# A change to a kernel

A Trainium2 kernel in raw Bass. Each change is traced through the code before it is run; then its result is given, and at the end why.

## The inputs

The reference program's inputs, by name, type and shape:

~~~text
x: float32 [1, 256, 512]
ctx_1024: float32 [1, 25088, 512]
L0_xattn_Wq_c: float32 [512, 512]
L0_xattn_bq_c: float32 [512]
L0_xattn_Wk_s: float32 [512, 512]
L0_xattn_bk_s: float32 [512]
L0_xattn_Wv_s: float32 [512, 512]
L0_xattn_bv_s: float32 [512]
L0_xattn_Wq_s: float32 [512, 512]
L0_xattn_bq_s: float32 [512]
L0_xattn_Wk_c: float32 [512, 512]
L0_xattn_bk_c: float32 [512]
L0_xattn_Wv_c: float32 [512, 512]
L0_xattn_bv_c: float32 [512]
L0_xattn_Wg: float32 [512, 1024]
L0_xattn_bg: float32 [512]
L0_attn_Wq: float32 [512, 1024]
L0_attn_bq: float32 [1024]
L0_attn_Wk: float32 [512, 1024]
L0_attn_bk: float32 [1024]
L0_attn_Wv: float32 [512, 1024]
L0_attn_bv: float32 [1024]
L0_attn_Wo: float32 [1024, 512]
L0_ffn_gate_w: float32 [512, 32]
L0_ffn_shared_gate_w: float32 [512, 1024]
L0_ffn_shared_up_w: float32 [512, 1024]
L0_ffn_shared_down_w: float32 [1024, 512]
L0_ffn_routed_gate_w: float32 [32, 512, 1024]
L0_ffn_routed_up_w: float32 [32, 512, 1024]
L0_ffn_routed_down_w: float32 [32, 1024, 512]
~~~

## The kernel

This version passes the check below. Parts that the changes do not touch are left out, as marked.

~~~python
import concourse.bass as bass
from concourse import mybir
from contextlib import ExitStack
F32 = mybir.dt.float32
F32R = mybir.dt.float32r
BF16 = mybir.dt.bfloat16
I32 = mybir.dt.int32
ACT = mybir.ActivationFunctionType
ALU = mybir.AluOpType
AX_X = mybir.AxisListType.X
P = 128
D = 512
NQ = 256
NK = 25088
HC = D // P
QT = NQ // P
BLK = 512
NB = NK // BLK
NS = NB // 2
Q = 32
G = P // Q
KT = BLK // P
NSEL = 2 * NQ
NH = 16
DK = 64
DA = NH * DK
AC = DA // P
HB = 4
SB = 3
E = 32
FI = 1024
IC = FI // P
SLOT = 32
OV = NQ // SLOT - 1
RING = 2
NR = 8
NSH = 12
JG = P // SLOT
GW = FI // JG
XSCALE = float(D) ** -0.5
ASCALE = float(DK) ** -0.5
EPS = 1e-5
LOWEST = -3.0e38
MASKED = -1.0e30
assert NB * BLK == NK and NB % 2 == 1 and NS % 2 == 0 and (E - NSH) % RING == 0 and NSEL == HC * P
class Chain:
    def __init__(self, eng, sem):
        self.eng, self.sem, self.n, self.i, self.per = eng, sem, 0, None, 0
    def __call__(self, ins):
        self.n += 1
        ins.then_inc(self.sem, 1)
        self.eng.wait_ge(self.sem, self.n if self.i is None else self.i * self.per + self.n)
    def enter(self, i, per):
        self.i, self.per, self.mark = i, per, self.n
    def leave(self, trips):
        assert self.n - self.mark == self.per, self.n - self.mark
        self.n, self.i = self.mark + self.per * trips, None
def perceiver_layer(nc, a):
    with ExitStack() as ctx:
        LOW = 16512
        RINGB = 81888
        WB = D * FI * 4 // P
        def at(name, shape, dt, offset):
            return nc.alloc_sbuf_tensor_at(name, shape, dt, offset=offset)
        cursor = [LOW]
        def place(name, shape, dt=F32):
            size = 4 if dt in (F32, F32R, I32) else 2
            for s in shape[1:]:
                size *= s
            t = at(name, shape, dt, cursor[0])
            cursor[0] += (size + 31) // 32 * 32
            assert cursor[0] <= RINGB, (name, cursor[0])
            return t
        ident = place("ident", [P, P])
        identb = place("identb", [P, P], BF16)
        maskb = place("maskb", [P, P], BF16)
        ones = place("ones", [P, P])
        upper = place("upper", [P, P])
        iota32i = place("iota32i", [P, SLOT], I32)
        iota32 = place("iota32", [P, SLOT])
        slot_tab_i = place("slot_tab_i", [P, E + OV], I32)
        slot_tab = place("slot_tab", [P, E + OV])
        x = place("x", [P, QT, D])
        cols = place("cols", [P, 32])
        st = place("st", [P, 116])
        w_router = place("w_router", [P, HC, E])
        small = cursor[0]
        acc = place("acc", [P, QT, D])
        pt_hi = place("pt_hi", [P, 2, QT * KT, P], F32R)
        q_hi = place("q_hi", [P, HC, NQ], F32R)
        q_lo = place("q_lo", [P, HC, NQ], F32R)
        s2c = place("s2c", [P, QT, D])
        s2c_t = place("s2c_t", [P, HC, NQ])
        w_gate2 = place("w_gate2", [P, HC, D])
        acc_t = at("acc_t", [P, HC, NQ], F32, small + 4096)
        c2s = at("c2s", [P, QT, D], F32, small + 16384)
        c2s_t = at("c2s_t", [P, HC, NQ], F32, small + 36864)
        gate = at("gate", [P, QT, D], F32, small)
        an = at("an", [P, QT, D], F32, small + 8192)
        a_t = at("a_t", [P, HC, NQ], F32, small + 12288)
        q_t = at("q_t", [P, AC, NQ], F32, small)
        o_t = at("o_t", [P, AC, NQ], F32, small)
        k_t = at("k_t", [P, AC, NQ], F32, small + 24576)
        va = at("va", [P, QT, DA], F32, small + 32768)
        rows = at("rows", [P, 5 * D], F32, small + 40960)
        patt = at("patt", [P, HB, 384], F32, small + 40960)
        patt_t = at("patt_t", [P, HB, 384], F32, small + 51200)
        assert small + 51200 + HB * 384 * 4 <= RINGB
        cursor[0] = small
        y = place("y", [P, QT, D])
        y_t = place("y_t", [P, HC, NQ])
        low_at = cursor[0]
        cursor[0] = low_at + 2 * WB
        h_t = place("h_t", [P, 2, NQ])
        slot_row = place("slot_row", [P, NQ])
        xg = place("xg", [P, HC, SLOT])
        gsel = place("gsel", [P, QT, SLOT])
        sg = place("sg", [P, GW])
        hh = place("hh", [P, GW])
        hh_t = place("hh_t", [P, IC, SLOT])
        dd = place("dd", [P, D])
        scat_at = cursor[0]
        scat = place("scat", [P, NQ])
        slot_rep = at("slot_rep", [P, QT, P], F32, scat_at)
        cmp = place("cmp", [P, E, OV])
        eo_i = place("eo_i", [P, 8], I32)
        logits = place("logits", [P, QT, E])
        onehot = place("onehot", [P, QT, E])
        scaled_hot = place("scaled_hot", [P, QT, E])
        ahead = place("ahead", [P, QT, E])
        more_hot = place("more_hot", [P, QT, SLOT])
        iota_m = place("iota_m", [P, E])
        counts, extra, before, upto0, upto1 = (place(n, [P, E])[:, :] for n in
                                               ("counts", "extra", "before", "upto0", "upto1"))
        pre = [upto0, upto1]
        thr = place("thr", [P, OV])[:, :]
        eo = place("eo", [P, OV + 1])[:, :]
        tsel = place("tsel", [P, QT, OV])[:, :, :]
        tok = place("tok", [P, 10 * QT])
        maxlog, tscale, eidm, rank, passes, tile_no, rem, is_more, s_first, s_more = (
            tok[:, k * QT:(k + 1) * QT] for k in range(10))
        kb = HC * BLK * 4
        ctt = [at(f"ctt{k}", [P, HC, BLK], F32, RINGB + k * kb) for k in range(2)]
        ctt_lo = [at(f"ctt_lo{k}", [P, HC, BLK], F32R, RINGB + k * kb) for k in range(2)]
        ctt_hi = [at(f"ctt_hi{k}", [P, HC, BLK], F32R, RINGB + (2 + k) * kb) for k in range(2)]
        nat = [at(f"nat{k}", [P, KT, D], F32, RINGB + (4 + k) * kb) for k in range(2)]
        nat_lo = [at(f"nat_lo{k}", [P, KT, D], F32R, RINGB + (4 + k) * kb) for k in range(2)]
        nat_hi = [at(f"nat_hi{k}", [P, KT, D], F32R, RINGB + (6 + k) * kb) for k in range(2)]
        end_nat = at("end_nat", [P, KT, D], F32, RINGB + kb)
        end_nat_lo = at("end_nat_lo", [P, KT, D], F32R, RINGB + kb)
        end_nat_hi = at("end_nat_hi", [P, KT, D], F32R, RINGB + 3 * kb)
        pexp = at("pexp", [P, 2, QT * KT, P], F32, RINGB + 8 * kb)
        turned = at("turned", [P, G, 2, QT * KT, Q], F32, RINGB + 9 * kb)
        end_pt_hi = at("end_pt_hi", [P, QT * KT, P], F32R, RINGB + 9 * kb)
        end_pt_lo = at("end_pt_lo", [P, QT * KT, P], F32R, RINGB + 9 * kb + 4096)
        pt = at("pt", [P, G, 2, QT * KT, Q], F32, RINGB + 10 * kb)
        pt_lo = at("pt_lo", [P, 2, QT * KT, P], F32R, RINGB + 11 * kb)
        xn = at("xn", [P, QT, D], F32, RINGB + 10 * kb)
        c_t = at("c_t", [P, HC, NQ], F32, small + 20480)
        bias2 = at("bias2", [P, NQ], F32, small + 24576)
        bqs_rep = at("bqs_rep", [P, HC, P], F32, small + 25600)
        o = RINGB + 11 * kb
        qc_t = at("qc_t", [P, HC, NQ], F32, o)
        kc_t = at("kc_t", [P, HC, NQ], F32, o + 4096)
        o = RINGB + 12 * kb
        sc2 = at("sc2", [P, 4, NQ], F32, o)
        pavg = at("pavg", [P, QT, NQ], F32, o + 4096)
        pavg_t = at("pavg_t", [P, QT, NQ], F32, o + 6144)
        o = RINGB + 13 * kb
        kq_t = at("kq_t", [P, HC, NQ], F32, o)
        vc = at("vc", [P, QT, D], F32, o + 4096)
        o = RINGB + 12 * kb
        w_qc, w_ks, w_kc, w_qs, w_vc, sel_t = (at(n, [P, HC, D], F32, o + k * kb) for k, n in
                                              enumerate(("w_qc", "w_ks", "w_kc", "w_qs", "w_vc", "sel_t")))
        w_vs = at("w_vs", [P, HC, D], F32, RINGB)
        w_gate1 = at("w_gate1", [P, HC, D], F32, RINGB + 2 * kb)
        w_q = at("w_q", [P, HC, DA], F32, RINGB + 2 * 3 * WB)
        w_k = at("w_k", [P, HC, DA], F32, RINGB + (2 * 3 + 1) * WB)
        w_v = at("w_v", [P, HC, DA], F32, RINGB + (2 * 3 + 2) * WB)
        w_o = at("w_o", [P, AC, D], F32, RINGB + 2 * 3 * WB)
        wg_shared = at("wg_shared", [P, HC, FI], F32, RINGB)
        wu_shared = at("wu_shared", [P, HC, FI], F32, RINGB + WB)
        wd_shared = at("wd_shared", [P, IC, D], F32, RINGB + 2 * WB)
        tile_at = [RINGB + 3 * WB, RINGB + 4 * WB, RINGB + 5 * WB, low_at, RINGB + 7 * WB, RINGB + 8 * WB, low_at + WB, RINGB + 6 * WB]
        wide = [at(f"wide{p}", [P, HC, FI], F32, tile_at[p]) for p in range(NR)]
        deep = [at(f"deep{p}", [P, IC, D], F32, tile_at[p]) for p in range(NR)]
        ring_homes = [(0, 1, 2), (7, 4, 5)]
        ps = ctx.enter_context(nc.psum_tensor("ps", [P, 8, 512], F32))
        def bank(k, n=1):
            return ps[:, k, :] if n == 1 else ps[:, k:k + n, :]
        b_qc, b_kc, b_ks, b_qs = cols[:, 0:4], cols[:, 4:8], cols[:, 8:12], cols[:, 12:16]
        b_q, b_k = cols[:, 16:24], cols[:, 24:32]
        r_vc, r_vs, r_g, r_v = rows[:, 0:D], rows[:, D:2 * D], rows[:, 2 * D:3 * D], rows[:, 3 * D:5 * D]
        names = """
        x_loaded0 x_loaded1 cols_loaded rows_loaded wqc_loaded wks_loaded wkc_loaded wqs_loaded wvc_loaded sel_loaded
        wg2_loaded wg1_loaded wvs_loaded nat_loaded0 nat_loaded1 ctt_loaded0 ctt_loaded1 end_nat_loaded strips_stored pt_loaded watt_loaded wo_loaded
        gsh_loaded ush_loaded dsh_loaded
        tile_loaded0 tile_loaded1 tile_loaded2 tile_loaded3 tile_loaded4 tile_loaded5 tile_loaded6 tile_loaded7
        wr_loaded out_stored
        identb_made ident_made consts_made pool_step dve_step act_step
        var_ready sd_ready
        xn_ready ct_in_psum ct_ready0 ct_ready1 qc_in_psum qc_ready kc_in_psum kc_ready qk_in_psum cb_in_psum
        cb_ready qhi_ready qlo_ready rep_ready bias2_in_psum bias2_ready kq_in_psum kq_ready vc_in_psum vc_ready
        sc2_in_psum sc2_taken neg2_ready p2_ready pavg_ready pavgt_in_psum pavgt_ready s2ct_in_psum s2ct_ready
        s2c_in_psum s2c_ready
        nat_hi_ready nat_lo_ready ctt_hi_ready ctt_lo_ready scores_ready bias_ready exp_ready alpha_ready
        turned_ready end_pt_in_psum pt_hi_ready pt_lo_ready products_done end_products acc_ready
        acct_in_psum acct_ready c2s_in_psum c2s_ready c2st_in_psum c2st_ready gate_in_psum z_ready
        gate_ready an_ready at_in_psum at_ready qa_in_psum qa_ready ka_in_psum ka_ready
        va_in_psum va_ready
        as_in_psum abias_ready aexp_ready aprob_ready apt_in_psum apt_ready aot_in_psum aot_ready ao_in_psum
        y_ready yt_in_psum yt_ready logits_in_psum maxlog_ready token_scale_ready onehot_ready ranks_in_psum counts_in_psum
# ... lines 213 to 217 left out
        s = {n: ctx.enter_context(nc.semaphore(n)) for n in names}
# ... lines 219 to 223 left out
        def cell(k, n=1):
            return st[:, k:k + n]
# ... lines 226 to 230 left out
        lrec, max2, neg2, sum2, rec2 = cell(42, 2), cell(44, 4), cell(48, 4), cell(52, 4), cell(80, 4)
        amax, aneg, asum, arec = ([cell(k + 2 * m, 2) for m in range(HB)] for k in (60, 68, 84, 92))
        var, sd, newt, eps = cell(76, 2), cell(78, 2), cell(58, 2), cell(26, 1)
        strips = nc.dram_tensor("strips", (P, G, 2 * QT * KT * Q), F32, kind="Internal").ap()
        block = ctx.enter_context(nc.Block())
        head_bank = [6, 7, 2]
        def turn_place(e, k):
            return (3 * e + k) % NR
        def turn_count(e, k):
            return ((3 * e + k) // NR + 1) * 16
        def turns_at(p):
            return [i for i in range(3 * NSH) if i % NR == p]
        side = [slice(h * D // 2, (h + 1) * D // 2) for h in range(2)]
        def down_bank(h):
            return 3 - h
        def piece_bank(h, t):
            return 6 + t if h == 0 else t
        def tile_view(p, k):
            return deep[p] if k == 2 else wide[p]
# ... lines 250 to 254 left out
        def chunks(w, n=P):
            return w.rearrange("(c p) n -> p c n", p=n)
        def runs(w):
            return w.rearrange("(p c) n -> p (c n)", c=HC)
        def flat(t):
            return t[:, :, :].rearrange("p c n -> p (c n)")
        def every_fourth(t, k, c):
            return t[:, k, c:D:HC]
        @block.sync
        def _(sp):
            for t in range(QT):
                sp.dma_start(x[:, t, :], a["x"].rearrange("a (t p) d -> p (a t) d", p=P)[:, t, :]).then_inc(x_loaded[t], 16)
            sp.dma_start(flat(w_qc), runs(a["w_qc_t"])).then_inc(s["wqc_loaded"], 16)
            sp.dma_start(cols[:, :], a["bias_cols"]).then_inc(s["cols_loaded"], 16)
            sp.dma_start(flat(w_kc), runs(a["w_kc_t"])).then_inc(s["wkc_loaded"], 16)
            sp.dma_start(w_ks[:, :, :], chunks(a["w_ks"])).then_inc(s["wks_loaded"], 16)
            sp.dma_start(w_qs[:, :, :], chunks(a["w_qs"])).then_inc(s["wqs_loaded"], 16)
            def load_columns(b, par):
                sp.dma_start(ctt[par][:, :, :], chunks(a["ctx_t"])[:, :, bass.ds(b * BLK, BLK)]).then_inc(ctt_loaded[par], 16)
            def load_rows(b, dst, sem):
                sp.dma_start(dst[:, :, :], a["ctx_rows"][bass.ds(b * BLK, BLK), :].rearrange("(t p) d -> p t d", p=P)
                             ).then_inc(sem, 16)
            def spread(u):
                sp.wait_ge(s["turned_ready"], u * 2 + 2)
                for g in range(G):
                    sp.dma_start(strips.rearrange("(k j) g n -> j k g n", k=G)[:, :, g, :],
                                 turned[g * Q:(g + 1) * Q, :, :, :, :].rearrange("j k h w i -> j k (h w i)")
                                 ).then_inc(s["strips_stored"], 16)
                sp.wait_ge(s["strips_stored"], u * (16 * G) + 16 * G)
                sp.dma_start(pt[:, :, :, :, :].rearrange("p g h w i -> p (g h w i)"), strips.rearrange("p g n -> p (g n)")
                             ).then_inc(s["pt_loaded"], 16)
            def pair(u, last=False):
# ... lines 287 to 289 left out
                if last:
                    load_rows(NB - 1, end_nat, s["end_nat_loaded"])
                else:
                    load_columns(u * 2 + 3, 1)
                sp.wait_ge(s["products_done"], u * 2 - 1)
                load_rows(u * 2, nat[0], nat_loaded[0])
                spread(u)
                sp.wait_ge(s["products_done"], u * 2)
                load_rows(u * 2 + 1, nat[1], nat_loaded[1])
            load_columns(0, 0)
            load_columns(1, 1)
            sp.dma_start(sel_t[:, :, :], chunks(a["sel_t"])).then_inc(s["sel_loaded"], 16)
            load_rows(0, nat[0], nat_loaded[0])
            load_rows(1, nat[1], nat_loaded[1])
            sp.dma_start(flat(w_vc), runs(a["w_vc_t"])).then_inc(s["wvc_loaded"], 16)
            sp.dma_start(rows[:, :], a["bias_rows"].partition_broadcast(P)).then_inc(s["rows_loaded"], 16)
            sp.dma_start(w_gate2[:, :, :], chunks(a["w_g_t"][D:2 * D, :])).then_inc(s["wg2_loaded"], 16)
            sp.dma_start(flat(w_router), runs(a["w_router"])).then_inc(s["wr_loaded"], 16)
            sp.wait_ge(s["scores_ready"], 1)
            load_columns(2, 0)
            sp.wait_ge(s["scores_ready"], 2)
            load_columns(3, 1)
            spread(0)
            half = HC // 2 * DA
            for u, dst, src, h in ((1, w_k, "w_k", 0), (2, w_k, "w_k", 1), (3, w_v, "w_v", 0), (4, w_v, "w_v", 1),
                                   (5, w_q, "w_q", 0), (6, w_q, "w_q", 1)):
                pair(u)
                sp.dma_start(flat(dst)[:, h * half:(h + 1) * half], runs(a[src])[:, h * half:(h + 1) * half]
                             ).then_inc(s["watt_loaded"], 16)
            with sp.Fori(7, NS - 1) as u:
                pair(u)
            pair(NS - 1, last=True)
            sp.wait_ge(s["scores_ready"], NB)
            sp.dma_start(w_vs[:, :, :], chunks(a["w_vs_t"])).then_inc(s["wvs_loaded"], 16)
            sp.dma_start(w_gate1[:, :, :], chunks(a["w_g_t"][0:D, :])).then_inc(s["wg1_loaded"], 16)
            def expert_weights(e):
                return (a["r_gate"][bass.ds(e, 1)].rearrange("a (p c) n -> p (a c n)", c=HC),
                        a["r_up"][bass.ds(e, 1)].rearrange("a (p c) n -> p (a c n)", c=HC),
                        a["r_down"][bass.ds(e, 1)].rearrange("a (p m) n -> p (a m n)", m=IC))
            tile_done = [s["gate_done"], s["up_done"], s["down_done"]]
            def load_tile(e, k, p):
                sp.dma_start(flat(tile_view(p, k)), expert_weights(e)[k]).then_inc(tile_loaded[p], 16)
            def load_turn(e, k):
                load_tile(e, k, turn_place(e, k))
            sp.wait_ge(s["end_products"], 2 * QT)
            for k in range(3):
                load_turn(0, k)
            sp.dma_start(wd_shared[:, :, :], chunks(a["s_down"])).then_inc(s["dsh_loaded"], 16)
            sp.wait_ge(s["c2s_in_psum"], QT)
            sp.dma_start(flat(wg_shared), runs(a["s_gate"])).then_inc(s["gsh_loaded"], 16)
            sp.wait_ge(s["gate_in_psum"], QT)
            sp.dma_start(flat(wu_shared), runs(a["s_up"])).then_inc(s["ush_loaded"], 16)
            sp.wait_ge(s["qa_in_psum"], AC)
            sp.dma_start(w_o[:, :, :], chunks(a["w_o"])).then_inc(s["wo_loaded"], 16)
            sp.wait_ge(s["ka_in_psum"], AC)
            load_turn(1, 1)
            sp.wait_ge(s["va_in_psum"], 4)
            load_turn(1, 0)
            load_turn(1, 2)
            sp.wait_ge(s["aot_in_psum"], AC)
            load_turn(2, 0)
            sp.wait_ge(s["ao_in_psum"], 2)
            load_turn(2, 1)
            for i in range(NR, 3 * NSH):
                e, k = i // 3, i % 3
                e_was, k_was = (i - NR) // 3, (i - NR) % 3
                sp.wait_ge(tile_done[k_was], e_was + 1)
                load_turn(e, k)
            for odd in range(RING):
                for k in range(3):
                    p = ring_homes[odd][k]
                    e_was, k_was = turns_at(p)[-1] // 3, turns_at(p)[-1] % 3
                    sp.wait_ge(tile_done[k_was], e_was + 1)
                    load_tile(NSH + odd, k, p)
            with sp.Fori(NSH // RING + 1, E // RING - 1) as g:
                for odd in range(RING):
                    for k in range(3):
                        sp.wait_ge(tile_done[k], g * RING + odd - 1)
                        load_tile(g * RING + odd, k, ring_homes[odd][k])
            for k in range(3):
                sp.wait_ge(tile_done[k], E - 3)
                load_tile(E - 2, k, ring_homes[0][k])
            for k in range(2):
                sp.wait_ge(tile_done[k], E - 2)
                load_tile(E - 1, k, ring_homes[1][k])
            sp.wait_ge(s["down_done"], E - 2)
            last_down = flat(deep[ring_homes[1][2]])
            sp.dma_start(last_down[:, 0:IC // 2 * D], expert_weights(E - 1)[2][:, 0:IC // 2 * D]).then_inc(s["last_loaded0"], 16)
            sp.dma_start(last_down[:, IC // 2 * D:], expert_weights(E - 1)[2][:, IC // 2 * D:]).then_inc(s["last_loaded1"], 16)
            sp.wait_ge(s["overflow_known"], 1)
            more = sp.value_load(eo_i[0:1, 7:8], min_val=0, max_val=OV)
            with sp.If(more > 0):
                with sp.Fori(0, OV) as o:
                    e = sp.value_load(eo_i[0:1, bass.ds(o, 1)], min_val=0, max_val=E - 1)
                    sp.wait_ge(s["down_done"], o + E)
                    g_w, u_w, d_w = expert_weights(e)
                    sp.dma_start(flat(wg_shared), g_w).then_inc(s["gsh_loaded"], 16)
                    sp.dma_start(flat(wu_shared), u_w).then_inc(s["ush_loaded"], 16)
                    sp.dma_start(flat(wd_shared), d_w).then_inc(s["dsh_loaded"], 16)
            for h in range(2):
                sp.wait_ge(s["out_ready"], h + 1)
# ... lines 391 to 415 left out
        def _(pe):
            mm = pe.matmul
            def keep_warm(n, k):
                for _ in range(n):
                    mm(ps[:, k, 0:P], identb[:, :], identb[:, :], start=True, stop=True)
            def transposes(src, dst, sem, rows_n=QT, cols_n=HC):
                for t in range(rows_n):
                    for c in range(cols_n):
                        last = pe.transpose(dst[:, c, t * P:(t + 1) * P], src[:, t, c * P:(c + 1) * P], ident[:, :])
                last.then_inc(sem, 1)
            def transpose_tile(t, src, ready, sem):
                pe.wait_ge(ready, t + 1)
                for c in range(HC):
                    last = pe.transpose(ps[:, t, c * P:(c + 1) * P], every_fourth(src, t, c), ident[:, :])
                last.then_inc(sem, 1)
            def project_tile(t, out, w, act, outs, sem=None, every=1):
                for o in outs:
                    for c in range(HC):
                        last = mm(out[:, o, t * P:(t + 1) * P], w[:, c, o * P:(o + 1) * P], act[:, c, t * P:(t + 1) * P],
                                  start=(c == 0), stop=(c == HC - 1))
                    if sem is not None and o % every == every - 1:
                        last.then_inc(sem, 1)
            def by_chunk(k, n=HC):
                return ps[:, k:k + n // 2, :].rearrange("p b (h n) -> p (b h) n", n=NQ)
            def weight_stationary(out, w, act, n_out, sem):
                for o in range(n_out):
                    for c in range(HC):
                        last = mm(out[:, o, :], w[:, c, o * P:(o + 1) * P], act[:, c, :], start=(c == 0), stop=(c == HC - 1))
                last.then_inc(sem, 1)
            def scores(b, par, banks_taken=True):
# ... lines 446 to 449 left out
                for q in range(QT):
                    for c in range(HC):
                        qh, ql = q_hi[:, c, q * P:(q + 1) * P], q_lo[:, c, q * P:(q + 1) * P]
                        o = ps[:, 2 * par + q, :]
                        mm(o, qh, ctt_hi[par][:, c, :], start=(c == 0), stop=False)
                        mm(o, qh, ctt_lo[par][:, c, :], start=False, stop=False)
                        last = mm(o, ql, ctt_hi[par][:, c, :], start=False, stop=(c == HC - 1))
                last.then_inc(s["scores_ready"], 1)
            def products(b, half, acc_bank, p_hi, p_lo, n_hi, n_lo, first, final):
                pe.wait_ge(s["nat_hi_ready"], b + 1)
                pe.wait_ge(s["nat_lo_ready"], b + 1)
                pe.wait_ge(s["pt_hi_ready"], b + 1)
                pe.wait_ge(s["pt_lo_ready"], b + 1)
                for q in range(QT):
                    for t in range(KT):
                        o, w = ps[:, acc_bank + q, :], q * KT + t
                        mm(o, p_hi[:, w, :], n_hi[:, t, :], start=(first and t == 0), stop=False)
                        mm(o, p_hi[:, w, :], n_lo[:, t, :], start=False, stop=False)
                        last = mm(o, p_lo[:, w, :], n_hi[:, t, :], start=False, stop=(final and t == KT - 1))
                last.then_inc(s["products_done"], 1)
            def pair_product(u, half):
                if half == 0:
                    pe.wait_ge(s["acc_ready"], u + 1)
                products(u * 2 + half, half, 6, pt_hi[:, half, :, :], pt_lo[:, half, :, :], nat_hi[half], nat_lo[half],
                         first=(half == 0), final=(half == 1))
            def end_transposes():
                pe.wait_ge(s["exp_ready"], NB)
                for w in range(QT * KT):
                    last = pe.transpose(ps[:, 4 + w // KT, w % KT * P:(w % KT + 1) * P], pexp[:, 0, w, :], ident[:, :])
                last.then_inc(s["end_pt_in_psum"], 1)
            pe.wait_ge(s["identb_made"], 1)
# ... lines 481 to 485 left out
            pe.wait_ge(s["wqc_loaded"], 16)
            project_tile(0, by_chunk(2), w_qc, c_t, range(HC // 2))
            transpose_tile(1, xn, s["xn_ready"], s["ct_in_psum"])
            project_tile(0, by_chunk(2), w_qc, c_t, range(HC // 2, HC))
            pe.wait_ge(s["ct_ready1"], 1)
            project_tile(1, by_chunk(2), w_qc, c_t, range(HC), s["qc_in_psum"], HC)
            pe.wait_ge(s["consts_made"], 1)
            pe.wait_ge(s["wkc_loaded"], 16)
            weight_stationary(by_chunk(4), w_kc, c_t, HC, s["kc_in_psum"])
            pe.wait_ge(s["qc_ready"], 1)
            pe.wait_ge(s["wks_loaded"], 16)
# ... lines 497 to 505 left out
            for c in range(HC):
                last = mm(ps[:, 4, 0:NQ], bqs_rep[:, c, :], kc_t[:, c, :], start=(c == 0), stop=(c == HC - 1))
            last.then_inc(s["bias2_in_psum"], 1)
            pe.wait_ge(s["qlo_ready"], 1)
# ... lines 510 to 523 left out
            for t in range(QT):
                for c in range(HC):
                    last = mm(ps[:, 4 + t, :], c_t[:, c, t * P:(t + 1) * P], w_vc[:, c, :], start=(c == 0), stop=(c == HC - 1))
            last.then_inc(s["vc_in_psum"], 1)
            scores(2, 0)
# ... lines 529 to 551 left out
            def gate2_part(t, cs):
                for c in cs:
                    last = mm(ps[:, 2 + t, :], s2c_t[:, c, t * P:(t + 1) * P], w_gate2[:, c, :],
                              start=(c == 0), stop=(t == 1 and c == HC - 1))
                return last
            def tile_products(b, q, acc_bank, p_hi, p_lo, n_hi, n_lo, first, final):
# ... lines 558 to 561 left out
                o = ps[:, acc_bank + q, :]
                for t in range(KT):
                    w = q * KT + t
                    mm(o, p_hi[:, w, :], n_hi[:, t, :], start=(first and t == 0), stop=False)
                    mm(o, p_hi[:, w, :], n_lo[:, t, :], start=False, stop=False)
                    last = mm(o, p_lo[:, w, :], n_hi[:, t, :], start=False, stop=(final and t == KT - 1))
                if final:
                    last.then_inc(s["end_products"], 1)
            def first_block(q):
                tile_products(NB - 3, q, 6, pt_hi[:, 0, :, :], pt_lo[:, 0, :, :], nat_hi[0], nat_lo[0], first=True, final=False)
            def second_block(q):
                tile_products(NB - 2, q, 6, pt_hi[:, 1, :, :], pt_lo[:, 1, :, :], nat_hi[1], nat_lo[1], first=False, final=True)
            def last_block(q):
                tile_products(NB - 1, q, 4, end_pt_hi, end_pt_lo, end_nat_hi, end_nat_lo, first=True, final=True)
            def acc_transposes(t):
                pe.wait_ge(s["acc_ready"], NS + 1 + t)
                for c in range(HC):
                    last = pe.transpose(ps[:, 6 + t, c * P:(c + 1) * P], acc[:, t, c * P:(c + 1) * P], ident[:, :])
                last.then_inc(s["acct_in_psum"], 1)
            def c2s_tile(t):
                pe.wait_ge(s["acct_ready"], t + 1)
                pe.wait_ge(s["wvs_loaded"], 16)
                for c in range(HC):
                    last = mm(ps[:, t, :], acc_t[:, c, t * P:(t + 1) * P], w_vs[:, c, :], start=(c == 0), stop=(c == HC - 1))
                last.then_inc(s["c2s_in_psum"], 1)
            def c2s_transposes(t):
                pe.wait_ge(s["c2s_ready"], t + 1)
                for c in range(HC):
                    last = pe.transpose(ps[:, 4 + t, c * P:(c + 1) * P], c2s[:, t, c * P:(c + 1) * P], ident[:, :])
                last.then_inc(s["c2st_in_psum"], 1)
            def gate1_tile(t):
                pe.wait_ge(s["c2st_ready"], t + 1)
                pe.wait_ge(s["wg1_loaded"], 16)
                for c in range(HC):
                    last = mm(ps[:, 2 + t, :], c2s_t[:, c, t * P:(t + 1) * P], w_gate1[:, c, :],
                              start=False, stop=(t == 0 and c == HC - 1))
                return last
# ... lines 599 to 611 left out
            c2s_tile(1)
            gate1_tile(0).then_inc(s["gate_in_psum"], 1)
            c2s_transposes(1)
            gate2_part(1, range(HC // 2))
            gate1_tile(1)
            transpose_tile(0, an, s["an_ready"], s["at_in_psum"])
            gate2_part(1, range(HC // 2, HC)).then_inc(s["gate_in_psum"], 1)
            v_bank = [6, 7, 3, 5]
            k_bank = [0, 0, 1, 1, 4, 4, 5, 5]
            def values(t, n):
                for c in range(HC):
                    last = mm(ps[:, v_bank[2 * t + n], :], a_t[:, c, t * P:(t + 1) * P], w_v[:, c, n * D:(n + 1) * D],
                              start=(c == 0), stop=(c == HC - 1))
                last.then_inc(s["va_in_psum"], 1)
            def keys(o):
                for c in range(HC):
                    last = mm(ps[:, k_bank[o], (o % 2) * NQ:(o % 2 + 1) * NQ], w_k[:, c, o * P:(o + 1) * P], a_t[:, c, :],
                              start=(c == 0), stop=(c == HC - 1))
                last.then_inc(s["ka_in_psum"], 1)
# ... lines 631 to 649 left out
            def pair_scores(c):
                if 2 * c + 1 >= SB:
                    pe.wait_ge(s["aexp_ready"], 2 * c + 2 - SB)
                halves = [(ps[:, head_bank[(2 * c + k) % SB], :], slice(k * DK, (k + 1) * DK)) for k in range(2)]
                for o, rows64 in halves:
                    mm(o[:, 0:P], q_t[rows64, c, 0:P], k_t[rows64, c, 0:P], start=True, stop=True)
                for o, rows64 in halves:
                    mm(o[:, P:3 * P], q_t[rows64, c, P:2 * P], k_t[rows64, c, :], start=True, stop=True)
                for o, _ in halves:
                    mm(o[:, 2 * P:3 * P], identb[:, :], maskb[:, :], start=False, stop=True, skip_group_check=True
                       ).then_inc(s["as_in_psum"], 1)
            def head_transposes(h):
                pe.wait_ge(s["aprob_ready"], h + 1)
                for k in range(3):
                    last = pe.transpose(ps[:, h % 2, k * P:(k + 1) * P], patt[:, h % HB, k * P:(k + 1) * P], ident[:, :])
                last.then_inc(s["apt_in_psum"], 1)
            def pair_products(c):
                pe.wait_ge(s["apt_ready"], 2 * c + 2)
                if c:
                    pe.wait_ge(s["aot_ready"], c)
                heads = [(ps[DK * k:DK * (k + 1), 4, :], 2 * c + k) for k in range(2)]
                for o, h in heads:
                    mm(o[:, 0:NQ], va[:, 0, h * DK:(h + 1) * DK], patt_t[:, h % HB, 0:NQ], start=True, stop=True)
                for o, h in heads:
                    last = mm(o[:, P:NQ], va[:, 1, h * DK:(h + 1) * DK], patt_t[:, h % HB, NQ:NQ + P], start=False, stop=True,
                              skip_group_check=True)
                last.then_inc(s["aot_in_psum"], 1)
            def output_part(c, t):
                pe.wait_ge(s["aot_ready"], c + 1)
                last = mm(ps[:, 3 + 2 * t, :], o_t[:, c, t * P:(t + 1) * P], w_o[:, c, :], start=(c == 0), stop=(c == AC - 1))
                if c == AC - 1:
                    last.then_inc(s["ao_in_psum"], 1)
# ... lines 682 to 727 left out
            def shared_gate(i, cs=range(HC)):
                if i:
                    pe.wait_ge(s["sh_silu_ready"], i)
                for c in cs:
                    last = mm(ps[:, 7, 0:NQ], wg_shared[:, c, i * P:(i + 1) * P], y_t[:, c, :], start=(c == 0), stop=(c == HC - 1))
                if c == HC - 1:
                    last.then_inc(s["sh_gate_in_psum"], 1)
            def shared_up(i):
                if i:
                    pe.wait_ge(s["sh_h_ready"], i)
                else:
                    pe.wait_ge(s["ush_loaded"], 16)
                for c in range(HC):
                    last = mm(ps[:, 6, 0:NQ], wu_shared[:, c, i * P:(i + 1) * P], y_t[:, c, :], start=(c == 0), stop=(c == HC - 1))
                last.then_inc(s["sh_up_in_psum"], 1)
# ... lines 743 to 751 left out
            def gather(n):
                pe.wait_ge(s["gsel_ready"], n + 1)
                for t in range(QT):
                    for j in range(JG):
                        last = mm(ps[j * SLOT:(j + 1) * SLOT, 2, 0:P], gsel[:, t, :], y[:, t, j * P:(j + 1) * P],
                                  start=(t == 0), stop=(t == QT - 1))
                last.then_inc(s["gather_in_psum"], 1)
            gather(0)
            def shared_down(i):
                pe.wait_ge(s["sh_h_ready"], i + 1)
                pe.wait_ge(s["dsh_loaded"], 16)
                for t in range(QT):
                    last = mm(ps[:, 4 + t, :], h_t[:, i % 2, t * P:(t + 1) * P], wd_shared[:, i, :], start=False, stop=True,
                              skip_group_check=True)
                if i == IC - 1:
                    last.then_inc(s["sh_down_done"], 1)
            def shared_part(kind, i):
                if kind == "gate":
                    shared_gate(i)
                elif kind == "up":
                    shared_up(i)
                else:
                    shared_down(i)
# ... lines 775 to 838 left out
            def turn_tile(n, k):
                p = turn_place(n, k)
                return tile_view(p, k), tile_loaded[p], turn_count(n, k)
# ... lines 842 to 845 left out
            def ring_expert(n, i, odd, **kw):
                def ring_tile(k):
                    p = ring_homes[odd][k]
                    return tile_view(p, k), tile_loaded[p], i * 16 + (len(turns_at(p)) + 1) * 16
                expert(n, [ring_tile(k) for k in range(3)], **kw)
# ... lines 851 to 865 left out
        def _(act):
            step = Chain(act, s["act_step"])
            def deviation(k, t0=0, t1=QT):
                act.wait_ge(s["var_ready"], k + t1 - t0)
                act.activation(sd[:, t0:t1], mv[:, 2 * t0 + 1:2 * t1:2], ACT.Sqrt, bias=eps).then_inc(s["sd_ready"], 1)
            def columns_hi(b, par, sixteens):
                act.wait_ge(ctt_loaded[par], sixteens)
                act.activation(ctt_hi[par][:, :, :], ctt[par][:, :, :], ACT.Copy).then_inc(s["ctt_hi_ready"], 1)
            def rows_hi(u, par):
                act.wait_ge(nat_loaded[par], u * 16 + 16)
                act.activation(nat_hi[par][:, :, :], nat[par][:, :, :], ACT.Copy).then_inc(s["nat_hi_ready"], 1)
            def probs_hi(u, half):
                act.wait_ge(s["pt_loaded"], u * 16 + 16)
                act.activation(pt_hi[:, half, :, :].rearrange("p w (g i) -> p w g i", g=G),
                               pt[:, :, half, :, :].rearrange("p g w i -> p w g i"), ACT.Copy).then_inc(s["pt_hi_ready"], 1)
            def exps(u, par, halves=2):
                act.wait_ge(s["bias_ready"], u + 1)
                for half in range(halves):
                    for q in range(QT):
                        last = act.activation(pexp[:, half, q * KT:(q + 1) * KT, :].rearrange("p t n -> p (t n)"),
                                              ps[:, 2 * half + q, :], ACT.Exp, bias=nbias[:, q:q + 1],
                                              accum_out=rsum[par][:, 2 * half + q:2 * half + q + 1])
                    last.then_inc(s["exp_ready"], 1)
                act.activation(alpha[par], dmax, ACT.Exp).then_inc(s["alpha_ready"], 1)
            def pair(u, par):
                columns_hi(u * 2 + 1, 1, u * 16 + 16)
                rows_hi(u - 1, 0)
                probs_hi(u - 1, 0)
                act.wait_ge(s["products_done"], u * 2 - 2)
                probs_hi(u - 1, 1)
                rows_hi(u - 1, 1)
                exps(u, par)
                columns_hi(u * 2 + 2, 0, u * 16 + 32)
            deviation(0, 0, 1)
            deviation(1, 1, 2)
            act.wait_ge(s["ct_in_psum"], 1)
            act.activation(c_t[:, :, 0:P], ps[:, 0, :].rearrange("p (c n) -> p c n", n=P), ACT.Copy).then_inc(s["ct_ready0"], 1)
            act.wait_ge(s["cols_loaded"], 16)
            columns_hi(0, 0, 16)
# ... lines 905 to 944 left out
            act.wait_ge(s["end_nat_loaded"], 16)
            act.activation(end_nat_hi[:, :, :], end_nat[:, :, :], ACT.Copy).then_inc(s["nat_hi_ready"], 1)
            act.wait_ge(s["end_pt_in_psum"], 1)
            act.activation(end_pt_hi[:, :, :].rearrange("p (q t) n -> p q (t n)", q=QT), bank(4, 2), ACT.Copy
                           ).then_inc(s["pt_hi_ready"], 1)
            def acc_columns(t):
                act.wait_ge(s["acct_in_psum"], t + 1)
                act.activation(acc_t[:, :, t * P:(t + 1) * P], ps[:, 6 + t, :].rearrange("p (c n) -> p c n", n=P), ACT.Copy
                               ).then_inc(s["acct_ready"], 1)
            def c2s_columns(t):
                act.wait_ge(s["c2st_in_psum"], t + 1)
                act.activation(c2s_t[:, :, t * P:(t + 1) * P], ps[:, 4 + t, :].rearrange("p (c n) -> p c n", n=P), ACT.Copy
                               ).then_inc(s["c2st_ready"], 1)
            def gate_tile(t):
                act.wait_ge(s["z_ready"], t + 1)
                act.activation(gate[:, t, :], gate[:, t, :], ACT.Sigmoid).then_inc(s["gate_ready"], 1)
            def a_columns(t):
                act.wait_ge(s["at_in_psum"], t + 1)
                act.activation(a_t[:, :, t * P:(t + 1) * P], ps[:, t, :].rearrange("p (c n) -> p c n", n=P), ACT.Copy
                               ).then_inc(s["at_ready"], 1)
# ... lines 965 to 978 left out
            def head_exps(h):
                act.wait_ge(s["abias_ready"], h + 1)
                o, m = ps[:, head_bank[h % SB], :], h % HB
                act.activation(patt[:, m, 0:P], o[:, 0:P], ACT.Exp, bias=aneg[m][:, 0:1], scale=ASCALE,
                               accum_out=asum[m][:, 0:1])
                act.activation(patt[:, m, P:3 * P], o[:, P:3 * P], ACT.Exp, bias=aneg[m][:, 1:2], scale=ASCALE,
                               accum_out=asum[m][:, 1:2]).then_inc(s["aexp_ready"], 1)
            def head_probs_out(h):
                act.wait_ge(s["apt_in_psum"], h + 1)
                act.activation(patt_t[:, h % HB, :], ps[:, h % 2, 0:3 * P], ACT.Copy).then_inc(s["apt_ready"], 1)
            def pair_out(c):
                act.wait_ge(s["aot_in_psum"], c + 1)
                act.activation(o_t[:, c, :], ps[:, 4, 0:NQ], ACT.Copy).then_inc(s["aot_ready"], 1)
# ... lines 992 to 1006 left out
            def shared_silu(i):
                act.wait_ge(s["sh_gate_in_psum"], i + 1)
                act.activation(h_t[:, i % 2, :], ps[:, 7, 0:NQ], ACT.Silu).then_inc(s["sh_silu_ready"], 1)
            def expert(n, shared=()):
                act.wait_ge(s["gate_done"], n + 1)
                act.activation(sg[:, :], ps[:, 0, 0:GW], ACT.Silu).then_inc(s["silu_ready"], 1)
                for kind, i in shared:
                    if kind == "gate":
                        shared_silu(i)
# ... lines 1016 to 1027 left out
        def _(dve):
            step = Chain(dve, s["dve_step"])
            def row_stats(t):
                step(dve.bn_stats(stats[:, 6 * t:6 * t + 6], x[:, t, :]))
                dve.bn_aggr(mv[:, 2 * t:2 * t + 2], stats[:, 6 * t:6 * t + 6]).then_inc(s["var_ready"], 1)
# ... lines 1033 to 1050 left out
            def columns_lo(b, par):
                dve.wait_ge(s["ctt_hi_ready"], b + 1)
                dve.tensor_tensor(ctt_lo[par][:, :, :], ctt[par][:, :, :], ctt_hi[par][:, :, :].bitcast(F32),
                                  ALU.subtract).then_inc(s["ctt_lo_ready"], 1)
            def rows_lo(b, src, hi, lo):
                dve.wait_ge(s["nat_hi_ready"], b + 1)
                dve.tensor_tensor(lo[:, :, :], src[:, :, :], hi[:, :, :].bitcast(F32),
                                  ALU.subtract).then_inc(s["nat_lo_ready"], 1)
            def probs_lo(b, half):
                dve.wait_ge(s["pt_hi_ready"], b + 1)
                dve.tensor_tensor(pt_lo[:, half, :, :].rearrange("p w (g i) -> p w g i", g=G),
                                  pt[:, :, half, :, :].rearrange("p g w i -> p w g i"),
                                  pt_hi[:, half, :, :].rearrange("p w (g i) -> p w g i", g=G).bitcast(F32),
                                  ALU.subtract).then_inc(s["pt_lo_ready"], 1)
            def block_max(b, half):
                dve.wait_ge(s["scores_ready"], b + 1)
                return dve.reduce_max(bmax[:, 2 * half:2 * half + 2], bank(2 * half, 2), AX_X)
            def pair_bias(par, halves=2):
                top = bmax[:, 0:2]
                if halves == 2:
                    step(dve.tensor_tensor(btop, bmax[:, 0:2], bmax[:, 2:4], ALU.max))
                    top = btop
                step(dve.tensor_tensor(btop, top, cb, ALU.add))
                step(dve.tensor_tensor(mrun[par], mrun[1 - par], btop, ALU.max))
                dve.tensor_tensor(nbias, cb, mrun[par], ALU.subtract)
                dve.tensor_tensor(dmax, mrun[1 - par], mrun[par], ALU.subtract).then_inc(s["bias_ready"], 1)
            def turn(b, half):
                dve.wait_ge(s["exp_ready"], b + 1)
                dve.transpose(turned[:, :, half, :, :], pexp[:, half, :, :].rearrange("p w (k j) -> p k w j", k=G)
                              ).then_inc(s["turned_ready"], 1)
            def accumulate(u, par, acc_bank=6, halves=2):
                dve.wait_ge(s["products_done"], u * 2 + halves)
                dve.wait_ge(s["alpha_ready"], u + 1)
                for q in range(QT):
                    dve.scalar_tensor_tensor(acc[:, q, :], acc[:, q, :], alpha[par][:, q:q + 1], ps[:, acc_bank + q, :],
                                             ALU.mult, ALU.add)
                step(dve.tensor_tensor(lrun, lrun, alpha[par], ALU.mult))
                if halves == 2:
                    step(dve.tensor_tensor(lrun, lrun, rsum[par][:, 2:4], ALU.add))
                dve.tensor_tensor(lrun, lrun, rsum[par][:, 0:2], ALU.add).then_inc(s["acc_ready"], 1)
                dve.wait_ge(s["acc_ready"], u + 2)
# ... lines 1092 to 1109 left out
            dve.wait_ge(s["ct_in_psum"], 2)
            dve.tensor_copy(c_t[:, :, P:2 * P], ps[:, 1, :].rearrange("p (c n) -> p c n", n=P)).then_inc(s["ct_ready1"], 1)
            dve.wait_ge(s["cols_loaded"], 16)
            dve.wait_ge(s["consts_made"], 1)
# ... lines 1114 to 1134 left out
            dve.wait_ge(s["bias2_in_psum"], 1)
            dve.tensor_copy(bias2[:, :], ps[:, 4, 0:NQ]).then_inc(s["bias2_ready"], 1)
            rows_lo(0, nat[0], nat_hi[0], nat_lo[0])
            block_max(0, 0)
# ... lines 1139 to 1202 left out
            def add_pair(q):
                dve.wait_ge(s["end_products"], 2 * q + 1)
                step(dve.scalar_tensor_tensor(acc[:, q, :], acc[:, q, :], alpha[1][:, q:q + 1], ps[:, 6 + q, :], ALU.mult, ALU.add))
            def add_last(q):
                dve.wait_ge(s["end_products"], 2 * q + 2)
                dve.scalar_tensor_tensor(acc[:, q, :], acc[:, q, :], alpha[0][:, q:q + 1], ps[:, 4 + q, :], ALU.mult, ALU.add
                                         ).then_inc(s["acc_ready"], 1)
            def c2s_out(t):
                dve.wait_ge(s["c2s_in_psum"], t + 1)
                dve.scalar_tensor_tensor(c2s[:, t, :], ps[:, t, :], lrec[:, t:t + 1], r_vs, ALU.mult, ALU.add
                                         ).then_inc(s["c2s_ready"], 1)
            def difference(t):
                dve.wait_ge(s["c2st_in_psum"], t + 1)
                step(dve.tensor_tensor(c2s[:, t, :], c2s[:, t, :], s2c[:, t, :], ALU.subtract))
            def gated(t):
                dve.wait_ge(s["gate_in_psum"], t + 1)
                dve.tensor_tensor(gate[:, t, :], ps[:, 2 + t, :], r_g, ALU.add).then_inc(s["z_ready"], 1)
                dve.wait_ge(s["gate_ready"], t + 1)
                step(dve.tensor_tensor(c2s[:, t, :], c2s[:, t, :], gate[:, t, :], ALU.mult))
                step(dve.tensor_tensor(x[:, t, :], x[:, t, :], c2s[:, t, :], ALU.add))
                row_stats(t)
            def value_rows(n):
                dve.wait_ge(s["va_in_psum"], n + 1)
                dve.tensor_tensor(va[:, n // 2, (n % 2) * D:(n % 2 + 1) * D], ps[:, v_bank[n], :],
                                  r_v[:, (n % 2) * D:(n % 2 + 1) * D], ALU.add).then_inc(s["va_ready"], 1)
# ... lines 1228 to 1243 left out
            def key_columns(o):
                dve.wait_ge(s["ka_in_psum"], o // 2 * 2 + 2)
                dve.tensor_scalar(k_t[:, o, :], ps[:, k_bank[o], (o % 2) * NQ:(o % 2 + 1) * NQ], b_k[:, o:o + 1], None,
                                  ALU.add).then_inc(s["ka_ready"], 1)
            def head_max(h):
                m, o = h % HB, ps[:, head_bank[h % SB], :]
                dve.wait_ge(s["as_in_psum"], h + 1)
                dve.reduce_max(amax[m][:, 0:1], o[:, 0:P], AX_X)
                step(dve.reduce_max(amax[m][:, 1:2], o[:, P:3 * P], AX_X))
                dve.tensor_scalar(aneg[m], amax[m], -ASCALE, None, ALU.mult).then_inc(s["abias_ready"], 1)
            def head_norm(h):
                m = h % HB
                dve.wait_ge(s["aexp_ready"], h + 1)
                step(dve.reciprocal(arec[m], asum[m]))
                dve.tensor_scalar(patt[:, m, 0:P], patt[:, m, 0:P], arec[m][:, 0:1], None, ALU.mult)
                dve.tensor_scalar(patt[:, m, P:3 * P], patt[:, m, P:3 * P], arec[m][:, 1:2], None, ALU.mult
                                  ).then_inc(s["aprob_ready"], 1)
# ... lines 1261 to 1297 left out
            def select(n):
                for t in range(QT):
                    last = dve.tensor_scalar(gsel[:, t, :], iota32[:, :], ahead[:, t, bass.ds(n, 1)], scaled_hot[:, t, bass.ds(n, 1)],
                                             ALU.is_equal, ALU.mult)
                last.then_inc(s["gsel_ready"], 1)
            def select_more(o):
                for t in range(QT):
                    last = dve.tensor_scalar(gsel[:, t, :], more_hot[:, t, :], tsel[:, t, bass.ds(o, 1)], None, ALU.mult)
                last.then_inc(s["gsel_ready"], 1)
            def tokens_in(n):
                dve.wait_ge(s["gather_in_psum"], n + 1)
                dve.transpose(xg[:, :, :], ps[:, 2, 0:P].rearrange("p (i c) -> p c i", c=HC)).then_inc(s["xg_ready"], 1)
# ... lines 1310 to 1324 left out
            def shared_h(i):
                dve.wait_ge(s["sh_up_in_psum"], i + 1)
                dve.wait_ge(s["sh_silu_ready"], i + 1)
                dve.tensor_tensor(h_t[:, i % 2, :], h_t[:, i % 2, :], ps[:, 6, 0:NQ], ALU.mult).then_inc(s["sh_h_ready"], 1)
# ... lines 1329 to 1419 left out
def kernel(**inputs):
# ... lines 1421 to 1425 left out
    def cut(b):
        return b.reshape(-1, P).T
# ... lines 1428 to 1442 left out
    aps = {k: nc.dram_tensor(f"in_{k}", v.shape, mybir.dt.from_np(v.dtype), kind="ExternalInput").ap()
           for k, v in arrays.items()}
    aps["out"] = nc.dram_tensor("out", (1, NQ, D), F32, kind="ExternalOutput").ap()
# ... lines 1446 to 1449 left out
~~~

## The check

Each version is built for the chip and then run in the instruction-level simulator with its race detector on. The run must end, and the outputs must be finite and agree with the reference within bounds. A version can fail by a data race, a semaphore race, a deadlock, NaN or inf, wrong values, a read of memory that it has not written, or a refusal by the build. The simulator fills memory that was never written with NaN and refuses most reads of bytes that still belong to an earlier tile. The race detector takes semaphore waits and drains, with what follows from them, as order. Queue order serves between TensorE's matmuls and transposes, except in the row-tile case below; on another engine it does not order a compute instruction's write after an earlier compute instruction's read, whatever the distance. It also counts as data races, when nothing orders them, two engines on one PSUM bank and 32-partition quadrant, reads included; two matmuls from different row tiles of one tiling mode into one bank and quadrant; and two Pool instructions in which different Q7 cores both read or both write the same 16 partitions, the cores being counted from each operand's start partition. A wait on an engine's compute instruction covers its earlier compute instructions. Most reads of SBUF or PSUM bytes last written under another tensor's name are refused, padding included.

## Change 1, to the kernel above

~~~diff
--- before.py
+++ after.py
@@ -84,7 +84,8 @@
         cols = place("cols", [P, 32])
         st = place("st", [P, 116])
         w_router = place("w_router", [P, HC, E])
-        small = cursor[0]
+        small = cursor[0] = (cursor[0] + 4095) // 4096 * 4096
+        LOOPB = RINGB // 4096 * 4096
         acc = place("acc", [P, QT, D])
         pt_hi = place("pt_hi", [P, 2, QT * KT, P], F32R)
         q_hi = place("q_hi", [P, HC, NQ], F32R)
@@ -104,8 +105,8 @@
         va = at("va", [P, QT, DA], F32, small + 32768)
         rows = at("rows", [P, 5 * D], F32, small + 40960)
         patt = at("patt", [P, HB, 384], F32, small + 40960)
-        patt_t = at("patt_t", [P, HB, 384], F32, small + 51200)
-        assert small + 51200 + HB * 384 * 4 <= RINGB
+        patt_t = at("patt_t", [P, HB, 384], F32, small + 16384)
+        assert small + 40960 + 5 * D * 4 <= LOOPB
         cursor[0] = small
         y = place("y", [P, QT, D])
         y_t = place("y_t", [P, HC, NQ])
@@ -140,21 +141,21 @@
         maxlog, tscale, eidm, rank, passes, tile_no, rem, is_more, s_first, s_more = (
             tok[:, k * QT:(k + 1) * QT] for k in range(10))
         kb = HC * BLK * 4
-        ctt = [at(f"ctt{k}", [P, HC, BLK], F32, RINGB + k * kb) for k in range(2)]
-        ctt_lo = [at(f"ctt_lo{k}", [P, HC, BLK], F32R, RINGB + k * kb) for k in range(2)]
-        ctt_hi = [at(f"ctt_hi{k}", [P, HC, BLK], F32R, RINGB + (2 + k) * kb) for k in range(2)]
-        nat = [at(f"nat{k}", [P, KT, D], F32, RINGB + (4 + k) * kb) for k in range(2)]
-        nat_lo = [at(f"nat_lo{k}", [P, KT, D], F32R, RINGB + (4 + k) * kb) for k in range(2)]
-        nat_hi = [at(f"nat_hi{k}", [P, KT, D], F32R, RINGB + (6 + k) * kb) for k in range(2)]
-        end_nat = at("end_nat", [P, KT, D], F32, RINGB + kb)
-        end_nat_lo = at("end_nat_lo", [P, KT, D], F32R, RINGB + kb)
-        end_nat_hi = at("end_nat_hi", [P, KT, D], F32R, RINGB + 3 * kb)
-        pexp = at("pexp", [P, 2, QT * KT, P], F32, RINGB + 8 * kb)
-        turned = at("turned", [P, G, 2, QT * KT, Q], F32, RINGB + 9 * kb)
-        end_pt_hi = at("end_pt_hi", [P, QT * KT, P], F32R, RINGB + 9 * kb)
-        end_pt_lo = at("end_pt_lo", [P, QT * KT, P], F32R, RINGB + 9 * kb + 4096)
-        pt = at("pt", [P, G, 2, QT * KT, Q], F32, RINGB + 10 * kb)
-        pt_lo = at("pt_lo", [P, 2, QT * KT, P], F32R, RINGB + 11 * kb)
+        ctt = [at(f"ctt{k}", [P, HC, BLK], F32, LOOPB + k * kb) for k in range(2)]
+        ctt_lo = [at(f"ctt_lo{k}", [P, HC, BLK], F32R, LOOPB + k * kb) for k in range(2)]
+        ctt_hi = [at(f"ctt_hi{k}", [P, HC, BLK], F32R, LOOPB + (2 + k) * kb) for k in range(2)]
+        nat = [at(f"nat{k}", [P, KT, D], F32, LOOPB + (4 + k) * kb) for k in range(2)]
+        nat_lo = [at(f"nat_lo{k}", [P, KT, D], F32R, LOOPB + (4 + k) * kb) for k in range(2)]
+        nat_hi = [at(f"nat_hi{k}", [P, KT, D], F32R, LOOPB + (6 + k) * kb) for k in range(2)]
+        end_nat = at("end_nat", [P, KT, D], F32, LOOPB + kb)
+        end_nat_lo = at("end_nat_lo", [P, KT, D], F32R, LOOPB + kb)
+        end_nat_hi = at("end_nat_hi", [P, KT, D], F32R, LOOPB + 3 * kb)
+        pexp = at("pexp", [P, 2, QT * KT, P], F32, LOOPB + 8 * kb)
+        turned = at("turned", [P, G, 2, QT * KT, Q], F32, LOOPB + 9 * kb)
+        end_pt_hi = at("end_pt_hi", [P, QT * KT, P], F32R, LOOPB + 9 * kb)
+        end_pt_lo = at("end_pt_lo", [P, QT * KT, P], F32R, LOOPB + 9 * kb + 4096)
+        pt = at("pt", [P, G, 2, QT * KT, Q], F32, LOOPB + 10 * kb)
+        pt_lo = at("pt_lo", [P, 2, QT * KT, P], F32R, LOOPB + 11 * kb)
         xn = at("xn", [P, QT, D], F32, RINGB + 10 * kb)
         c_t = at("c_t", [P, HC, NQ], F32, small + 20480)
         bias2 = at("bias2", [P, NQ], F32, small + 24576)
@@ -172,8 +173,8 @@
         o = RINGB + 12 * kb
         w_qc, w_ks, w_kc, w_qs, w_vc, sel_t = (at(n, [P, HC, D], F32, o + k * kb) for k, n in
                                               enumerate(("w_qc", "w_ks", "w_kc", "w_qs", "w_vc", "sel_t")))
-        w_vs = at("w_vs", [P, HC, D], F32, RINGB)
-        w_gate1 = at("w_gate1", [P, HC, D], F32, RINGB + 2 * kb)
+        w_vs = at("w_vs", [P, HC, D], F32, LOOPB + 2 * kb)
+        w_gate1 = at("w_gate1", [P, HC, D], F32, LOOPB)
         w_q = at("w_q", [P, HC, DA], F32, RINGB + 2 * 3 * WB)
         w_k = at("w_k", [P, HC, DA], F32, RINGB + (2 * 3 + 1) * WB)
         w_v = at("w_v", [P, HC, DA], F32, RINGB + (2 * 3 + 2) * WB)
@@ -336,9 +337,9 @@
                 load_turn(0, k)
             sp.dma_start(wd_shared[:, :, :], chunks(a["s_down"])).then_inc(s["dsh_loaded"], 16)
             sp.wait_ge(s["c2s_in_psum"], QT)
+            sp.dma_start(flat(wu_shared), runs(a["s_up"])).then_inc(s["ush_loaded"], 16)
+            sp.wait_ge(s["gate_in_psum"], QT)
             sp.dma_start(flat(wg_shared), runs(a["s_gate"])).then_inc(s["gsh_loaded"], 16)
-            sp.wait_ge(s["gate_in_psum"], QT)
-            sp.dma_start(flat(wu_shared), runs(a["s_up"])).then_inc(s["ush_loaded"], 16)
             sp.wait_ge(s["qa_in_psum"], AC)
             sp.dma_start(w_o[:, :, :], chunks(a["w_o"])).then_inc(s["wo_loaded"], 16)
             sp.wait_ge(s["ka_in_psum"], AC)
~~~

### Trace

1. The diff, hunk by hunk.
 - Hunk 1: `small` is rounded up to a multiple of 4096, and `LOOPB` is `RINGB` rounded down. All tensors placed from `small` shift.
 - Hunk 2: `patt_t` moves from `small + 51200` to `small + 16384`, and the assertion now bounds `rows` by `LOOPB`.
 - Hunk 3: the streaming buffers (`ctt*`, `nat*`, `end_*`, `pexp`, `turned`, `pt`, `pt_lo`) move from `RINGB` to `LOOPB`. `xn` stays.
 - Hunk 4: `w_vs` goes to `LOOPB + 2 * kb` and `w_gate1` to `LOOPB`.
 - Hunk 5: on the SP queue the `wu_shared` load now follows `c2s_in_psum`, and the `wg_shared` load follows `gate_in_psum`. Semaphores `ush_loaded` and `gsh_loaded` are touched.

2. Addresses for hunk 1. From 16512: `ident` to 17024, `identb` 17280, `maskb` 17536, `ones` 18048, `upper` 18560, the two iotas 18816, the two slot tables (160 each) 19136, `x` 23232, `cols` 23360, `st` 23840, `w_router` 24352. So `small` becomes 24576, 224 more than before. `LOOPB` is 19 * 4096 = 77824, which is 4064 below 81888. The first layout runs `acc` +0, `pt_hi` +4096, `q_hi` +12288, `q_lo` +16384, `s2c` +20480, `s2c_t` +24576, `w_gate2` +28672 to +36864, ending at 61440. `rows` spans 65536 to 75776, below 77824, so the assertion holds.

3. The second layout, added up because it is near the limit. `y` and `y_t` end at 32768, so `low_at` is 32768 = `small + 8192`. With `WB` = 16384, the two low tiles end at 65536. `h_t` 67584, `slot_row` 68608, `xg` 69120, `gsel` 69376, `sg` 70400, `hh` 71424, `hh_t` 72448, `dd` 74496, `scat` 75520, `cmp` 76416, `eo_i` 76448, `logits` through `more_hot` 77728, `iota_m` 77856, five columns 78496, `thr` 78528, `eo` 78560, `tsel` 78624, `tok` 78720. That is under 81888, so the build's space assertion holds. `iota_m` and later names now lie partly in `ctt[0]` at 77824. Their writers are in lines left out, so whether any is written during the loop cannot be settled here.

4. Hunk 3: do the shifted loop buffers meet fixed ones wrongly? `pt` is now 159744..167936 and contains `xn` (163808..167904), as intended. `pt_lo` is 167936..176128 and overlaps `qc_t` (172000..176096) and 32 bytes of `kc_t`. The older placement overlapped both of these too, and `pt_lo` is first written only after `pt_loaded`, behind the first score blocks. The buffers end at 176128, below `w_qc` and `w_q` at 180192. No new collision appears in the printed lines.

5. Hunk 4: `w_vs` occupies loop offset 16384..24576, the place of `ctt_hi[0]`; `w_gate1` occupies 0..8192, the place of `ctt[0]` and `ctt_lo[0]`. Both loads follow `sp.wait_ge(s["scores_ready"], NB)`. Block 48 is the last to read parity 0, and its matmuls are covered by that count. `end_nat` at 8192 and `end_nat_hi` at 24576 touch neither. This place is ordered by the `scores_ready` wait.

6. Hunk 5: `wu_shared` is at 98272..114656, loop offsets 20448..36832: tail of `w_vs`, `end_nat_hi`, part of `nat[0]`. `c2s_in_psum` at 2 means both `c2s_tile` calls finished with `w_vs`, and the earlier `end_products` wait at 4 covers the last products. `wg_shared` is at 81888..98272, over `w_gate1`, `end_nat` and the head of `w_vs`. `gate_in_psum` at 2 comes from `gate2_part(1, ...)`, issued after `gate1_tile(1)`; the Trainium skill's TensorE page states that matmuls start and complete in program order, so `w_gate1` is dead. `wd_shared` and tiles 0 to 2 sit behind `end_products`. The swap matches the new placement.

7. Hunk 2: what else lives at `small + 16384` .. `small + 22528`, that is 40960..47104? Early users are `q_lo`, `c2s`, `s2c` and `c_t`. `c2s` is last read by DVE in `gated`, with `step` waits, before `head_max`. ACT writes `patt_t` only after `apt_in_psum`, which follows `aprob_ready` from DVE. Against these earlier tenants the move is ordered.

8. The same bytes against the weight ring. `tile_at[3]` is `low_at`, 32768..49152, which contains all of `patt_t`. `turn_place(1, 0)` is (3 + 0) % 8 = 3, so `load_turn(1, 0)` writes `wide[3]` there. The old `patt_t` lay at +51200, beyond the low tiles' end at +40960. Is the load held until attention is over? The SP lines are `sp.wait_ge(s["va_in_psum"], 4)`, then `load_turn(1, 0)`, `load_turn(1, 2)`, and only then `sp.wait_ge(s["aot_in_psum"], AC)`. The guard releases the tile when `a_t` and its neighbours are dead, not when `patt_t` is.

9. Could unseen ordering put the fourth `values` late enough to close this? `pair_products(4)` uses heads 8 and 9, whose `va` columns 512..639 come from the second halves for both `t`. With the first halves also needed from pair 0, all four `values` groups must complete before `pair_products(4)`. Heads 10 to 15 still need `patt_t` afterwards: for head 12, slot 0, ACT executes `act.activation(patt_t[:, h % HB, :], ...)` at 40960..42496, and PE then reads it as `patt_t[:, h % HB, 0:NQ]`. Nothing in those chains waits on `tile_loaded[3]`, and the DMA waits on nothing from them.

10. Other tiles in that window: place 4 and place 5 are at RINGB + 7 and 8 `WB`, over `w_k` and `w_v`, guarded by `ka_in_psum` and `va_in_psum`. Place 6 at `low_at + WB`, 49152..65536, covers `k_t` and `va` and waits for `aot_in_psum` at 8. Only place 3 meets `patt_t`.

11. Weighing. The unordered pair is certain on any schedule: the 16 KiB-per-partition write into `wide[3]` against ACT writes and PE reads of `patt_t`. Its consequences could also be a read of bytes last written as `wide3`, wrong attention values, or damaged weights of expert 1, but the ACT write racing the DMA precedes the PE read that would be refused. The unseen `iota_m` writer is only a possibility. The forecast is a data race in SBUF between the ring load and the head-probability copies.

Verdict before the run: it fails with a data race (chance of passing: 3 in 100).

### Result

The version failed with a data race.

~~~text
RaceCondition: Single-core race (core 0)
WRITE(wide3_161) without proper synchronization with prior op WRITE(patt_t_81) which is Activation instruction #314, but this WRITE is only synchronized with Activation instructions through #313. The current op is SDMA packets on HWDGE queue of SP (qSPDynamicHW) engines 0,1,2,3,4,5,6,7,8,9,10,11,12,13,14,15 (#246 on engine 0).
Prior Instruction I-3197 : ACT Activation wait:S[apt_in_psum]>=3 out=[dt.float32@patt_t_81_set+768:[[1536, 128], [1, 384]]] in=[dt.float32@ps_set:[[4096, 128], [1, 384]], 0, 1, 0] func=ActivationFunctionType.Copy  update:S[apt_ready]++1
Current Instruction I-388 :  SP DMACopy wait:S[va_in_psum]>=4 out=[dt.float32@wide3_161_set:[[4096, 128], [1, 4096]]] in=[dt.float32@in_r_gate_set+524288:[[4096, 128], [1, 4096]]] queue=qSPDynamicHW mode=Copy oob_is_err=True cce_op=AluOpType.bypass single_packet=False ant_dge_precooked=True  update:S[tile_loaded3]+=16
~~~

## Trying a fix

Step 8 found this fault: DMA I-388 into `wide3_161` waits only for `va_in_psum` at 4, while ACT I-3197 writes `patt_t_81` in those bytes. The load needs the later `aot_in_psum` wait at `AC`, which keeps the new placement.

~~~diff
--- before.py
+++ after.py
@@ -346,7 +346,7 @@
             load_turn(1, 1)
             sp.wait_ge(s["va_in_psum"], 4)
-            load_turn(1, 0)
             load_turn(1, 2)
             sp.wait_ge(s["aot_in_psum"], AC)
+            load_turn(1, 0)
             load_turn(2, 0)
             sp.wait_ge(s["ao_in_psum"], 2)
~~~

The eighth `aot_in_psum` increment follows the last `patt_t` read, and PE waited for `apt_ready` at 16 before it, so every ACT write is covered too. Place 3 keeps its count of 16, and no printed attention step waits for `tile_loaded[3]`, so a deadlock is unlikely. The remaining risk is a second fault in the shifted buffers; `iota_m` is likely written after attention, because the old `patt_t` covered it. Chance of passing: 88 in 100.

The patched version passed the check.

The run confirms that the later `aot_in_psum` wait cures the fault for every head; the patched version was not run on a chip. The patch keeps the whole change and gives up only the overlap of expert 1's gate load with attention. Moving `patt_t` above the low tiles would keep that overlap, but `small + 51200` would end at 81920, 32 bytes past `RINGB`. The forecast's `iota_m` remark leans on left-out lines. No hunk was tested alone.

## Why change 1 failed

The deciding rule, which the race report applies, is that a wait orders a DMA only after what its count implies. A count of finished value matmuls does not imply that attention has ended.

The load stood behind the same wait in the passing kernel. Distance protected it: `patt_t` at `small + 51200` lay above the low tiles' end, `small + 40960`.

A chip would be exposed too: the Trainium skill's overview calls unsynchronised access to the same memory a real hazard. Weights could replace probabilities, or later copies could spoil expert 1's gate weights. No run shows such values.

The trace in hindsight. The forecast before the run was right. Step 8 decided it, by laying `wide[3]` over `patt_t` and reading the `va_in_psum` guard; step 9 showed that later heads still use the buffer. Step 9 works with head 12, while the run met the pair already at head 2.

Step 3 left open writers in left-out lines. In the patched version `iota_m` still ends at 77856, above 77824, and the names up to `tok`, ending at 78720, lie in `ctt[0]`; that version passes. Step 4's claim about the score blocks leaned partly on left-out lines; `pt_lo` over `qc_t` is unchanged in the patched version.

To carry over. When a buffer moves into bytes that a prefetched weight tile also uses, check that the waits before that prefetch cover the moved buffer's last write and read, and not only those of the earlier tenants, unless the buffer is used only after the weights are dead.
